# A change to a kernel

A Trainium2 kernel in raw Bass. Each change is traced through the code before it is run; then its result is given, and at the end why.

## The inputs

The reference program's inputs, by name, type and shape:

~~~text
x: float32 [1250, 1024]
src: int32 [41250]
dst: int32 [41250]
edge_weight: float32 [41250]
L0_gnn_bias: float32 [1024]
L0_mix_W_qkv: float32 [1024, 3072]
L0_mix_qn_w: float32 [1024]
L0_mix_kn_w: float32 [1024]
L0_mix_W_out: float32 [1024, 1024]
L0_mix_b_out: float32 [1024]
L0_ffn_norm_scale: float32 [1024]
L0_ffn_gate_w: float32 [1024, 8]
L0_ffn_gate_b: float32 [8]
L0_ffn_mlp1_w: float32 [8, 1024, 512]
L0_ffn_mlp1_b: float32 [8, 512]
L0_ffn_mlp2_w: float32 [8, 256, 1024]
L0_ffn_mlp2_b: float32 [8, 1024]
~~~

## The kernel

This version passes the check below. Parts that the changes do not touch are left out, as marked.

~~~python
from contextlib import ExitStack
import concourse.bass as bass
from concourse import mybir
F32 = mybir.dt.float32
F16 = mybir.dt.float16
I32 = mybir.dt.int32
U32 = mybir.dt.uint32
ALU = mybir.AluOpType
ACT = mybir.ActivationFunctionType
AX = mybir.AxisListType
ENG = mybir.EngineType
P = 128
N, D = 1250, 1024
TT = 125
NT = N // TT
KT = D // P
# ... lines 17 to 20 left out
BIAS = 2 * HID + D
# ... lines 22 to 25 left out
WINDOWS = D // WIN
# ... lines 27 to 35 left out
PIECE = 2048
# ... lines 37 to 44 left out
SX = 32.0
# ... lines 46 to 52 left out
A_AT = 40000
B_AT = A_AT + 65536
C_AT = B_AT + 32768
S_AT = C_AT + 32768
TOP = 212800
def build_gps_layer(nc, x, edges, gnn_bias, w_qkv, qn_w, kn_w, w_flat, b_out,
# ... lines 59 to 63 left out
    with ExitStack() as ctx:
# ... lines 65 to 68 left out
        sem = lambda name: ctx.enter_context(nc.semaphore(name))
        def view(at, shape, dt=F32):
            size = 2 if dt == F16 else 4
            n = 1
            for s in shape:
                n *= s
            assert at % 4 == 0 and at + n * size <= TOP, (at, shape)
            v = arena[:, at // 4:at // 4 + -(-n * size // 4)]
            if dt != F32:
                v = v.bitcast(dt)
            v = v[:, 0:n]
            if len(shape) == 2:
                v = v.rearrange("p (a b) -> p a b", a=shape[0])
            if len(shape) == 3:
                v = v.rearrange("p (a b c) -> p a b c", a=shape[0], b=shape[1])
            return v
        class Place:
            def __init__(self, at, end):
                self.at, self.end = at, end
            def __call__(self, shape, dt=F32):
# ... lines 89 to 91 left out
                v = view(self.at, shape, dt)
                self.at += -(-n // 32) * 32
                assert self.at <= self.end, (self.at, self.end)
                return v
        S = Place(S_AT, TOP)
        ident = S([P])
        ones = S([P])
        upper = S([P])
        zeros = S([P], F16)
        col_iota = S([P, 2], F16)
# ... lines 102 to 108 stand in the diff
        one_hot_at = S.at
# ... lines 110 to 115 stand in the diff
        wkv = view(A_AT, [2, KT, 2048], F16)
        ut = view(A_AT, [KT, N])
        ut16 = view(A_AT, [KT, 2 * NT // 2, AW], F16)
# ... lines 119 to 122 left out
        after_q = tail.at
        wq = [wq_first, tail([2, KT, P], F16)]
        acc_lo_part = [tail([8 * P], F16) for _ in range(6)]
        tail.at = after_q + 4 * KT * P
# ... lines 127 to 130 left out
        w_acc = view(C_AT, [WINDOWS * P])
        C = Place(C_AT, S_AT)
        edges_all = view(C_AT, [9 * P + 6], I32)
        src_i = C([3, P], I32); dst_i = C([3, P], I32)
        ew = C([3, P]); prev_i = C([3, 2], I32)
        assert C.at == C_AT + 9 * P * 4 + 32
# ... lines 137 to 142 left out
        step_iota = C([STEPS])
        win_pick = C([3, STEPS])
        win_f = C([STEPS])
# ... lines 146 to 152 stand in the diff
        vt_ = [B([PAIRS, 130], F16) for _ in range(2)]
        junk = B([512], F16)
        xs = [B([D]) for _ in range(2)] + xs_late
        B.at = B_AT + 2 * PIECE * 4
        acc_lo_part += [B([8 * P], F16) for _ in range(2)]
        wo = view(B_AT, [2, KT, D], F16)
        acc_hi_part = view(table_at, [WINDOWS // 8, 8 * P], F16)
        T = Place(table_at, TOP)
        xm = [T([D]) for _ in range(2)]
        tm = [T([D]) for _ in range(2)]
        xn2 = T([D])
# ... lines 164 to 167 left out
        after_quarter = T.at
        bias_b = T([D]); scale_b = T([D])
# ... lines 170 to 178 left out
        C = Place(C_AT, S_AT)
        bias = C([3 * BIAS])
# ... lines 181 to 185 left out
        rows = [T2([D]) for _ in range(2)]
        row_idx = [T2([1], I32) for _ in range(2)]
        rowT = [T2([2, KT, P], F16) for _ in range(2)]
        ysb = [T2([D]) for _ in range(2)]
# ... lines 190 to 200 left out
        place_hot = R([2 * NT, P], F16); block_token = R([2 * NT, BLOCKS], F16); block_hot = R([2 * NT, BLOCKS])
        R2 = Place(A_AT, A_AT + 40000)
        block_p = R2([2, 2 * NT, BLOCKS], F16); p_hl = R2([2, 2 * NT], F16)
# ... lines 204 to 212 stand in the diff
        part_out = [sem(f"part_out{h}") for h in range(2)]
# ... lines 214 to 220 stand in the diff
        dve_step = sem("dve_step"); act_step = sem("act_step"); pool_step = sem("pool_step")
        kv_zero = sem("kv_zero"); kvn_ready = sem("kvn_ready"); kvt_psum = sem("kvt_psum"); kvt_hi = sem("kvt_hi"); kvt_ready = sem("kvt_ready")
        qk_ready = sem("qk_ready"); q_sq = sem("q_sq"); m_mm = sem("m_mm"); m_hi = sem("m_hi"); m_done = sem("m_done")
# ... lines 224 to 253 left out
        START = 1
# ... lines 255 to 257 left out
            def done(self, ins):
                self.n += 1
                ins.then_inc(self.s, 1)
                self.eng.wait_ge(self.s, self.base + self.n)
# ... lines 262 to 275 left out
        kv_rows = w_qkv.rearrange("(k p) c -> p k c", p=P)
        def wkv_part(l, m):
# ... lines 278 to 285 stand in the diff
            return list(range(a, a + HALVES_OF[i]))
        def half_rows(ref, n):
# ... lines 288 to 290 left out
        Q_AT = {}
        for u in range(11):
            if u in (1, 3, 5, 7, 9, 10):
                Q_AT[u, "mid"] = KV_GROUPS + len(Q_AT)
            Q_AT[u, "end"] = KV_GROUPS + len(Q_AT)
        assert len(Q_AT) == Q_GROUPS
# ... lines 297 to 319 left out
        def _(sp):
            def load_x(i):
                if i >= 4:
                    sp.wait_ge(xt_psum, 2 * (i - 3))
# ... lines 324 to 332 stand in the diff
            load_wkv(2)
# ... lines 334 to 347 stand in the diff
                    sp.wait_ge(wkv_lo, 8)
                else:
# ... lines 350 to 357 left out
            def load_wq(t, h):
                if t > 0:
                    sp.wait_ge(q_mm, 6 * t + 3 * h - 3)
                for hl in range(2):
                    sp.dma_start(wq[h][:, hl].rearrange("p k c -> p (k c)"), split_dram[hl, t, :, h * D:(h + 1) * D]).then_inc(wq_in[h], 16)
            def load_wo(hl):
                for m in range(N_PIECE_O):
                    sp.dma_start(wo[:, hl, 2 * m:2 * m + 2, :], split_dram[hl, N_PIECE_Q + m].rearrange("p (k c) -> p k c", c=D)).then_inc(wo_in[hl], 16)
            def load_wg():
                for half in range(2):
                    for hl in range(2):
                        sp.dma_start(wg[:, hl, :, half * 512:half * 512 + 512],
                                     wg_dram[hl].rearrange("(k p c) -> p k c", p=P, c=D)[:, :, half * 512:half * 512 + 512]).then_inc(wg_in[half], 16)
            for i in range(NT):
                for n in halves(i):
                    if n == 2 * EARLY - 1:
                        sp.wait_ge(kv_mm, 4 * NT)
# ... lines 375 to 386 left out
            sp.wait_ge(kv_used, START + NT)
# ... lines 388 to 450 left out
            def load_bias(e, s):
                at = e % 3 * BIAS
                sp.dma_start(bias[:, at:at + 2 * HID], mlp1_b[e * 2 * HID:(e + 1) * 2 * HID].partition_broadcast(P)).then_inc(s, 16)
                sp.dma_start(bias[:, at + 2 * HID:at + BIAS], mlp2_b[e * D:(e + 1) * D].partition_broadcast(P)).then_inc(s, 16)
# ... lines 455 to 467 left out
            sp.wait_ge(gate_done, START + NT)
# ... lines 469 to 475 left out
            for e in range(3, E):
                done = sp.value_load(base_i[0:1, e - 2:e - 1], min_val=1, max_val=BLOCKS)
                sp.wait_ge(y_ready, START + done)
# ... lines 479 to 484 left out
        def _(pool):
            st = Steps(pool, pool_step)
            for s in (at_done,):
                pool.sem_inc(s, START)
# ... lines 489 to 499 left out
            pool.memset(zeros, 0.0).then_inc(consts, 1)
# ... lines 501 to 504 left out
            pool.wait_ge(kv_mm, 4 * NT)
            pool.memset(kvn, 0.0).then_inc(kv_zero, 1)
            pool.wait_ge(kv_used, START + NT)
# ... lines 508 to 512 left out
            def attend_lo(j, g, unit):
                pool.wait_ge(at_hi, unit + 1)
                pool.tensor_tensor(ut16[:, j, bass.ds(2 * g + 1, 1), :].rearrange("p o n -> p (o n)"), att[j % 2],
                                   ut16[:, j, bass.ds(2 * g, 1), :].rearrange("p o n -> p (o n)"), ALU.subtract).then_inc(at_done, 1)
# ... lines 517 to 519 left out
            pool.tensor_tensor(bias_b, bias_b, tm[1], ALU.add).then_inc(mixc_ready, 1)
            pool.wait_ge(mixc_ready, 1)
            def mix_in(i, h, t):
                pool.wait_ge(xm_in[h], 32 * (t + 1))
                pool.tensor_tensor(xm[h][0:TT], xm[h][0:TT], bias_b[0:TT], ALU.add).then_inc(xb_ready, 1)
            def mix_out(i, h):
                pool.wait_ge(t_ready, i + 1)
                pool.tensor_tensor(xm[h][0:TT], xm[h][0:TT], xn2[0:TT], ALU.add).then_inc(base_ready, 1)
# ... lines 528 to 554 left out
            for e in range(E - 1):
                for c, at in enumerate(([o // 2 for o in slot_off], [0, BIAS, 2 * BIAS])):
                    pool.memset(moves[:, c, e:e + 1], float(at[(e + 1) % 3] - at[e % 3])).then_inc(route_iota, 1)
# ... lines 558 to 565 left out
            def add_block(b, s):
# ... lines 567 to 572 left out
                pool.indirect_dma_start(out=out, out_offset=bass.IndirectOffsetOnAxis(ap=to_idx[s], axis=0), in_=ysb[s], in_offset=None,
                                        compute_op=ALU.add).then_inc(y_added, 16)
# ... lines 575 to 591 left out
        def _(pe):
            for s in (kv_used, gate_mm):
                pe.sem_inc(s, START)
            pe.wait_ge(consts, 11)
            rows_of = [P, P, LAST_ROWS]
            def first_counts():
                pe.wait_ge(table_step, 1)
                for r in range(3):
                    for q in range(r):
                        pe.matmul(bank[7][:, r:r + 1], ones[0:rows_of[q], :], n_win[0:rows_of[q], q:q + 1], start=(q == 0), stop=False)
                    mm = pe.matmul(bank[7][:, r:r + 1], upper[0:rows_of[r], :], n_win[0:rows_of[r], r:r + 1], start=(r == 0), stop=True)
                mm.then_inc(table_mm, 1)
# ... lines 604 to 609 left out
            def xt_half(i, half):
                o = bank[xt_bank(i, half)]
                for k in range(4):
                    mm = pe.transpose(o[:, k * TT:(k + 1) * TT], xs[i % 4][0:TT, (4 * half + k) * P:(4 * half + k + 1) * P], ident[0:TT, 0:TT])
                mm.then_inc(xt_psum, 1)
            def kv_unit(i, b, c0):
                for k in range(KT):
                    for n, (l, r) in enumerate(((0, 0), (0, 1), (1, 0))):
                        mm = pe.matmul(bank[b][0:TT, :], xt[:, l, k, tok(i)], wkv[:, r, k, c0:c0 + 512],
                                       start=(k == 0 and n == 0), stop=(k == KT - 1 and n == 2))
                mm.then_inc(kv_mm, 1)
            def kv_sums():
                for p in range(PAIRS):
                    for l, r in ((0, 0), (0, 1), (1, 0)):
                        mm = pe.matmul(bank[3 + p // 3][:, (p % 3) * 130:(p % 3) * 130 + 129], kt_[l][0:TT, p * P:(p + 1) * P],
                                       vt_[r][0:TT, p, 0:129], start=False, stop=False, skip_group_check=True)
                mm.then_inc(kv_used, 1)
# ... lines 627 to 631 left out
            def steps(n, zero_with, slot=None):
# ... lines 633 to 636 left out
                pe.wait_ge(acc_done, START + n)
                for half in range(2):
                    pe.matmul(bank[6 + half], zeros, zero_with, start=True, stop=False, skip_group_check=True)
                for j in range(G):
                    lo, key_hi, key_lo = (one_hot[h][:, m, :].rearrange("p (a k j) -> p a k j", a=G // 2, j=2)[:, j // 2, :, j % 2] for m in range(3))
                    o = windows[:, bass.ds(slot[j], P)]
# ... lines 643 to 660 stand in the diff
            pe.wait_ge(wkv_lo, 8)
            pe.wait_ge(kw_ready, 2)
            kv_unit(0, 1, 1536)
            any_kv = wkv[:, 0, 0, 0:512]
            pe.wait_ge(xt_done, 4)
            kv_unit(1, 0, 0)
            for b in range(3):
# ... lines 668 to 686 stand in the diff
            for i in range(2, NT):
                n = 4 * (i - 2)
                pe.wait_ge(xt_done, 2 * i + 2)
                kv_unit(i, 0, 0)
                slot = step_slots(n)
                pe.wait_ge(v_lo, 2 * i)
                kv_sums()
                steps(n, any_kv, slot)
# ... lines 695 to 701 stand in the diff
                steps(n + 2, any_kv)
                if i + 1 < NT:
                    pe.wait_ge(xt_done, 2 * i + 3)
                    xt_half(i + 1, 1)
                pe.wait_ge(kw_ready, 2 * i + 2)
                kv_unit(i, 1, 1536)
# ... lines 708 to 724 left out
            def sums_of_squares(g):
                pe.wait_ge(q_split, START + 3 * (KT - 1) + g + 1)
                pe.matmul(bank[SQUARES[g]][:, 0:GRP[g][1]], ones, qss[:, g, 0:GRP[g][1]], start=True, stop=True).then_inc(eps_mm, 1)
            def attend_unit(j, g, unit, early=False):
                if early:
                    pe.wait_ge(eps_ready, 1)
                if unit >= 2:
                    pe.wait_ge(at_f, START + unit - 1)
                pe.matmul(bank[unit_bank(unit)][:, 0:AW], head_mask, ut[:, j, g * AW:(g + 1) * AW], start=True, stop=True).then_inc(at_mm, 1)
            any_x = xt[:, 0, 0, 0:512]
            def q_units(t, first=False, last=False):
                for u in range(6):
# ... lines 737 to 740 left out
                    pe.wait_ge(q_evac, START + 6 * t + (max(u - 2, 0) if isinstance(t, int) and t == 0 else u - 2))
# ... lines 742 to 781 left out
            pe.wait_ge(acc_done, START + GROUPS)
            pe.wait_ge(wg_in[0], 32)
            pe.wait_ge(q_evac, START + 3 * KT)
# ... lines 785 to 791 left out
            pe.wait_ge(at_f, START + 4)
# ... lines 793 to 798 left out
            pe.wait_ge(at_done, START + PAIRS)
# ... lines 800 to 802 left out
            def mix_tile(i, h, t, attend=True):
# ... lines 804 to 808 left out
                if h == 0:
                    pe.wait_ge(at_done, START + PAIRS * (t + 1))
# ... lines 811 to 822 left out
            def gate_logits(i):
                pe.wait_ge(tt_done, 2 * (i + 1))
                pe.wait_ge(gate_done, START + i)
# ... lines 826 to 869 left out
            def down(b):
                off = pe.value_load(blk_i[0:1, bass.ds(b, 1)], min_val=0, max_val=TOP // 2 - 12288)
                pe.wait_ge(a_done, b + 1)
                pe.wait_ge(y_ready, START + b)
# ... lines 874 to 902 left out
        def _(act_e):
            a_ = act_e
            st = Steps(a_, act_step)
            for s in (q_evac,):
                a_.sem_inc(s, START)
            a_.wait_ge(consts, 11)
            a_.activation(tiny[:, 7:8], eps_x, ACT.Sqrt)
# ... lines 910 to 920 stand in the diff
                    a_.wait_ge(wkv_lo, 8)
                a_.wait_ge(stage_in[n % 2], 16 * (n // 2 + 1))
# ... lines 923 to 932 stand in the diff
                a_.activation(vt_[0][0:TT, 4 * c:4 * c + 4, 0:P], bank[2 - c][0:TT, :].rearrange("p (a b) -> p a b", b=P),
                              ACT.Copy, scale=tiny[0:TT, 4:5]).then_inc(v_hi, 1)
# ... lines 935 to 1004 stand in the diff
                    a_.activation(kvt[:, 0, 4 * b * P:4 * (b + 1) * P], bank[3 + b][:, :], ACT.Copy).then_inc(kvt_hi, 1)
            def fold_hi(n):
                k, half = divmod(n, 2)
                a_.wait_ge(m_mm, n + 1)
                a_.activation(wo[:, 0, k, half * 512:half * 512 + 512], bank[fold_bank(n)][:, :], ACT.Copy, scale=FOLD).then_inc(m_hi, 1)
            a_.wait_ge(qk_ready, 1)
            def acc_part_hi(k):
                a_.activation(acc_hi_part[:, k, :], w_acc[:, k * D:(k + 1) * D], ACT.Copy).then_inc(acc_hi, 1)
            def eps_part(g):
# ... lines 1014 to 1016 left out
                a_.activation(eps_row[:, GRP[g][0]:sum(GRP[g])], bank[SQUARES[g]][:, 0:GRP[g][1]], ACT.Sqrt, bias=eps_den, scale=64e-12 / D).then_inc(eps_ready, 1)
            def attend_hi(j, g, unit):
                a_.wait_ge(at_f, START + unit + 1)
                a_.activation(ut16[:, j, 2 * g, :], att[j % 2], ACT.Copy).then_inc(at_hi, 1)
            def q_turn(t, first=False, last=False):
                for u in range(6):
# ... lines 1023 to 1027 left out
                    a_.wait_ge(q_split, START + max(6 * t + u - 1, 0))
                    a_.activation(usq[u % 2][:, 0:n], bank[u % 3][:, 0:n], ACT.Square, scale=1.0 / (SX * SW)).then_inc(q_sq, 1)
                    a_.activation(ut[:, 2 * t + h, a:a + n], bank[u % 3][:, 0:n], ACT.Relu, scale=ks_sum[:, 2 * t + h:2 * t + h + 1]).then_inc(q_evac, 1)
# ... lines 1031 to 1039 left out
                    for k in splits(6 * t + u):
                        if k == 0:
                            a_.wait_ge(acc_done, START + GROUPS)
# ... lines 1043 to 1049 left out
            def mix_sqrt(i, h):
                a_.wait_ge(stat2_ready, 2 * i + 1)
                a_.activation(ln_sd[0:TT, h, :], ln_mv[0:TT, h, 1:2], ACT.Sqrt, bias=eps_b[0:TT]).then_inc(sd2_ready, 1)
                a_.wait_ge(stat2_ready, 2 * i + 2)
                a_.activation(tiny[0:TT, 1:2], tiny[0:TT, 0:1], ACT.Sqrt, bias=eps_t[0:TT], scale=1.0 / (ST * ST)).then_inc(sd2_ready, 1)
            def tt_copy(i):
                a_.wait_ge(tt_psum, i + 1)
                a_.wait_ge(gate_mm, START + i)
                for b in range(2):
                    a_.activation(tt[:, 4 * b:4 * b + 4, :], bank[4 + b][:, 0:4 * TT].rearrange("p (k n) -> p k n", n=TT), ACT.Copy).then_inc(tt_done, 1)
            def quarter_split(q):
# ... lines 1061 to 1063 left out
                a_.activation(quarter_part[q % 2][:, 0, :], quarter[q % 2], ACT.Copy, scale=SW).then_inc(quarter_hi, 1)
# ... lines 1065 to 1092 left out
            def row_hi(b, s, first=False):
# ... lines 1094 to 1096 left out
                for q in range(2):
                    a_.activation(rowT[s][:, 0, 4 * q:4 * q + 4, :], bank[2 + 2 * s + q][:, :].rearrange("p (k n) -> p k n", n=P), ACT.Copy).then_inc(rt_hi, 1)
            def act_hi(b):
                a_.wait_ge(at_psum, b + 1)
                a_.wait_ge(y_mm, b)
                a_.activation(actT[:, 0, :, :], bank[7][:, 0:2 * P].rearrange("p (k n) -> p k n", n=P), ACT.Copy).then_inc(a_hi, 1)
            def sigmoid(b):
                a_.wait_ge(glu_ready, b + 1)
                a_.wait_ge(act_ready, b)
                a_.activation(sg, glu, ACT.Sigmoid, scale=1.702).then_inc(sg_ready, 1)
            def scale_y(b, s):
                a_.wait_ge(y_ready, START + b + 1)
                a_.activation(ysb[s], ysb[s], ACT.Copy, scale=p_of[:, bass.ds(b, 1)]).then_inc(y_scaled, 1)
# ... lines 1110 to 1129 left out
        def _(v):
            st = Steps(v, dve_step)
            for s in (at_f, gate_done, y_ready, acc_done, q_split):
                v.sem_inc(s, START)
            v.wait_ge(consts, 11)
            flat = lambda a: a.rearrange("p a b -> p (a b)")
            def window_counts():
                v.wait_ge(table_in, 16)
                st.done(v.tensor_scalar(flat(hi_i), flat(src_i), 7, None, ALU.logical_shift_right))
                st.done(v.tensor_copy(flat(hi_f), flat(hi_i)))
                st.done(v.tensor_scalar(flat(hi_i), flat(src_i), P - 1, None, ALU.bitwise_and))
                v.tensor_copy(flat(lo_c), flat(hi_i))
                v.tensor_scalar(flat(big), flat(hi_f), float(D // P), 16384.0, ALU.is_ge, ALU.mult)
                st.done(v.tensor_copy(flat(key_c), flat(dst_i)))
                st.done(v.scalar_tensor_tensor(flat(key_c), flat(key_c), float(D // P), flat(hi_f), ALU.mult, ALU.add))
                st.done(v.tensor_tensor(flat(key_c), flat(key_c), flat(big), ALU.add))
                for c, col in ((0, 0), (1, P - 1)):
                    ins = v.tensor_scalar(ends_i[:, :, c], dst_i[:, :, col], 4, None, ALU.logical_shift_right)
                st.done(ins)
                st.done(v.tensor_scalar(prev_w, prev_i[:, :, 1], 4, None, ALU.logical_shift_right))
                st.done(v.tensor_scalar(w_prev, prev_w, float(WINDOWS - 1), 1.0, ALU.min, ALU.add))
                st.done(v.tensor_scalar(w_first, ends_i[:, :, 0], float(WINDOWS - 1), None, ALU.min))
                st.done(v.tensor_tensor(w_first, w_first, w_prev, ALU.min))
                st.done(v.tensor_scalar(w_last, ends_i[:, :, 1], float(WINDOWS - 1), None, ALU.min))
                v.scalar_tensor_tensor(n_win, w_last, 1.0, w_first, ALU.add, ALU.subtract).then_inc(table_step, 1)
            def window_picks():
# ... lines 1156 to 1159 left out
                for r in range(3):
                    st.done(v.tensor_scalar(pick[:, r, :], step_iota, first[:, r:r + 1], None, ALU.is_ge))
                    st.done(v.scalar_tensor_tensor(pick[:, r, :], step_iota, past[:, r:r + 1], pick[:, r, :], ALU.is_lt, ALU.mult))
                    ins = v.scalar_tensor_tensor(win_pick[:, r, :], step_iota, shift[:, r:r + 1], pick[:, r, :], ALU.add, ALU.mult)
# ... lines 1164 to 1168 left out
            def read_keys():
# ... lines 1170 to 1172 left out
                v.tensor_tensor(wlo, wsc, whi16, ALU.subtract)
                st.done(v.tensor_scalar(base_f, by_group(win_f)[:, :, 0], float(WINDOWS - G), None, ALU.min))
                v.tensor_scalar(base_at, base_f, float(P), None, ALU.mult)
                st.done(v.tensor_tensor(by_group(slot_f0), by_group(win_f), base_f.unsqueeze(2).to_broadcast([P, GROUPS + 2, G]), ALU.subtract))
                v.tensor_scalar(slot_at, slot_f0, 0.0, float(P), ALU.max, ALU.mult)
                v.wait_ge(table_mm, 5)
# ... lines 1179 to 1196 stand in the diff
                                xt[:, 0, 4 * half:4 * half + 4, tok(i)], ALU.subtract).then_inc(xt_done, 1)
            def wkv_part_lo(m):
                v.wait_ge(wkv_hi, m + 1)
                v.scalar_tensor_tensor(wkv_part(1, m), wide_part(m), SW, wkv_part(0, m), ALU.mult, ALU.subtract).then_inc(wkv_lo, 1)
            pairs_of = lambda a: a.rearrange("p (a k j) -> p a k j", a=G // 2, j=2)
            columns = col_iota.unsqueeze(1).to_broadcast([P, G // 2, P, 2])
            def make(n):
                s = n % 2
                cols = lambda a: a[:, n * G:(n + 1) * G].rearrange("p (a j) -> p a j", j=2).unsqueeze(2).to_broadcast([P, G // 2, P, 2])
                key_hot = pairs_of(one_hot[s][:, 1, :])
                v.tensor_tensor(key_hot, columns, cols(key16), ALU.is_equal).then_inc(hot_key, 1)
                v.tensor_tensor(pairs_of(one_hot[s][:, 0, :]), columns, cols(lo16), ALU.is_equal)
                v.wait_ge(hot_key, 2 * n + 1)
                v.tensor_tensor(pairs_of(one_hot[s][:, 2, :]), key_hot, cols(wlo), ALU.mult).then_inc(hot_key, 1)
                v.wait_ge(hot_key, 2 * n + 2)
                v.tensor_tensor(key_hot, key_hot, cols(whi16), ALU.mult).then_inc(hot_ready, 1)
            def accumulate(n):
                s = n % 2
                _, at = nc.values_load_multi_w_load_instructions(
                    base_at[0:1, bass.ds(n, 1)], engines=(ENG.DVE,), min_val=0, max_val=(WINDOWS - G) * P,
                    skip_runtime_bounds_check_because="the table clips the first window of a group to WINDOWS - G")
# ... lines 1218 to 1319 stand in the diff
                v.wait_ge(kv_used, START + NT)
                for b in range(3):
# ... lines 1322 to 1325 left out
                st.done(v.reciprocal(ks_inv, ks_sum))
# ... lines 1327 to 1329 left out
                for b in range(3):
                    n = min(3, PAIRS - 3 * b)
                    for r0 in (0, 64):
                        ins = v.tensor_tensor(kvn[r0:r0 + 64, 3 * b:3 * b + n, r0:r0 + 64],
                                              bank[3 + b][r0:r0 + 64, 0:390].rearrange("p (a b) -> p a b", b=130)[:, 0:n, r0:r0 + 64],
                                              ks_inv[r0:r0 + 64, 3 * b:3 * b + n].unsqueeze(2).to_broadcast([64, n, 64]), ALU.mult)
# ... lines 1336 to 1342 left out
            def fold_lo(n):
# ... lines 1344 to 1346 left out
                v.scalar_tensor_tensor(wo[:, 1, k, c], bank[fold_bank(n)][:, :], FOLD, wo[:, 0, k, c], ALU.mult, ALU.subtract).then_inc(m_done, 1)
            def acc_part_lo(k):
                v.wait_ge(acc_hi, k + 1)
                v.tensor_tensor(acc_lo_part[k], w_acc[:, k * D:(k + 1) * D], acc_hi_part[:, k, :], ALU.subtract).then_inc(acc_lo, 1)
            def q_unit(t, u):
# ... lines 1352 to 1354 left out
                v.wait_ge(q_split, START + 6 * t + u)
                v.tensor_tensor(qss[:, g, 0:n], qss[:, g, 0:n], usq[u % 2][:, 0:n], ALU.add).then_inc(q_split, 1)
            def attend_unit(j, g, unit):
# ... lines 1358 to 1362 left out
                if unit >= 2:
                    v.wait_ge(at_done, START + unit - 1)
                st.done(v.tensor_tensor(a, o[:, 0:AW], eps_row[:, cols], ALU.add))
                st.done(v.reciprocal(a, a))
                v.scalar_tensor_tensor(a, ut[:, j, cols], SQ, a, ALU.mult, ALU.mult).then_inc(at_f, 1)
            def q_turn(t, first=False, last=False):
# ... lines 1369 to 1375 stand in the diff
                    if first and u == 3:
                        kvt_lo()
# ... lines 1378 to 1392 left out
            def add_half(i, h, half):
# ... lines 1394 to 1397 left out
                v.scalar_tensor_tensor(xm[h][0:TT, c], o[0:TT, :], 1.0 / (SX * SW), xm[h][0:TT, c], ALU.mult, ALU.add).then_inc(x1_half, 1)
            def mix_norm(i, t, h):
# ... lines 1400 to 1403 left out
                v.bn_aggr(ln_mv[0:TT, h, :], ln_st[0:TT, h, :]).then_inc(stat2_ready, 1)
                v.wait_ge(sd2_ready, 2 * i + 1)
                st.done(v.reciprocal(ln_rs[0:TT, h, :], ln_sd[0:TT, h, :]))
                v.tensor_scalar(tiny[0:TT, 0:1], ln_mv[0:TT, h, 1:2], ln_rs[0:TT, h, :], ln_rs[0:TT, h, :], ALU.mult, ALU.mult).then_inc(stat2_ready, 1)
                v.wait_ge(base_ready, i)
                v.tensor_scalar(xn2[0:TT], xm[h][0:TT], ln_mv[0:TT, h, 0:1], ln_rs[0:TT, h, :], ALU.subtract, ALU.mult).then_inc(xn2_ready, 1)
# ... lines 1410 to 1413 left out
                v.scalar_tensor_tensor(tm[h][0:TT], xn2[0:TT], tiny[0:TT, 2:3], scale_b[0:TT], ALU.mult, ALU.mult).then_inc(t_ready, 1)
            def gate(i):
                v.wait_ge(gate_mm, START + i + 1)
                v.scalar_tensor_tensor(logits[0:TT, bass.ds(i, 1), :].rearrange("p a b -> p (a b)"), bank[6][0:TT, 0:E], 1.0 / ST, gate_bias[0:TT],
                                       ALU.mult, ALU.add).then_inc(gate_done, 1)
            def quarter_split(q):
                v.wait_ge(quarter_hi, q + 1)
                v.scalar_tensor_tensor(quarter_part[q % 2][:, 1, :], quarter[q % 2], SW, quarter_part[q % 2][:, 0, :], ALU.mult, ALU.subtract).then_inc(quarter_lo, 1)
# ... lines 1422 to 1466 left out
            v.wait_ge(gate_done, START + NT)
# ... lines 1468 to 1474 left out
            v.tensor_tensor(pe_[0:TT], top_v[0:TT, :, 1], top_v[0:TT, :, 0], ALU.subtract).then_inc(route_exp, 1)
# ... lines 1476 to 1479 left out
            v.tensor_tensor(flat(both[0:TT]), flat(oh[0][0:TT]), flat(oh[1][0:TT]), ALU.add).then_inc(route_mm, 1)
# ... lines 1481 to 1523 left out
            v.tensor_scalar(tok_of, bank[4][:, 0:BLOCKS], -1.0, 0.0, ALU.add, ALU.max).then_inc(tokens_ready, 1)
# ... lines 1525 to 1545 left out
            def swiglu(b):
                at = v.value_load(bias_i[0:1, bass.ds(b, 1)], min_val=0, max_val=2 * BIAS)
                v.wait_ge(h_mm, b + 1)
                v.scalar_tensor_tensor(hb, bank[6][:, :], 1.0 / (ST * SW), bias[:, bass.ds(at, 2 * HID)], ALU.mult, ALU.add).then_inc(h_evac, 1)
# ... lines 1550 to 1556 left out
                v.scalar_tensor_tensor(act, lin, SX, sg, ALU.mult, ALU.mult).then_inc(act_ready, 1)
            def act_lo(b):
                v.wait_ge(a_hi, b + 1)
                v.tensor_tensor(actT[:, 1, :, :], bank[7][:, 0:2 * P].rearrange("p (k n) -> p k n", n=P), actT[:, 0, :, :], ALU.subtract).then_inc(a_done, 1)
            def evac_y(b, s):
                at = v.value_load(bias_i[0:1, bass.ds(b, 1)], min_val=0, max_val=2 * BIAS)
# ... lines 1563 to 1630 left out
~~~

## The check

Each version is built for the chip and then run in the instruction-level simulator with its race detector on. The run must end, and the outputs must be finite and agree with the reference within bounds. A version can fail by a data race, a semaphore race, a deadlock, NaN or inf, wrong values, a read of memory that it has not written, or a refusal by the build. The simulator fills memory that was never written with NaN and refuses most reads of bytes that still belong to an earlier tile.

## Change 1, to the kernel above

~~~diff
--- before.py
+++ after.py
@@ -102,7 +102,7 @@
         eps_x = S([1]); eps_k = S([1]); eps_den = S([1]); eps_b = S([1]); eps_t = S([1])
         qnw = S([KT])
         ks_sum = S([PAIRS]); ks_inv = S([PAIRS])
-        ln_st = S([2, 12]); ln_mv = S([2, 2]); ln_sd = S([2, 1]); ln_rs = S([2, 1]); tiny = S([8])
+        ln_st = S([2, 12]); ln_mv = S([2, 2]); ln_sd = S([2, 1]); ln_rs = S([2, 1]); tiny = S([8]); row_st = S([2, 8])
         table_at = S.at
         key16 = S([STEPS], F16); lo16 = S([STEPS], F16); whi16 = S([STEPS], F16); wlo = S([STEPS], F16)
         slot_at = S([STEPS], I32); base_at = S([GROUPS + 2], I32)
@@ -110,6 +110,7 @@
         one_hot = [S([3, G * P], F16) for _ in range(2)]
         stage_at = S.at
         stage = [S([HALF]) for _ in range(2)]
+        xs_late_at = S.at
         xs_late = [S([D]) for _ in range(2)]
         wq_first = S([2, KT, P], F16)
         xt = view(XNT_AT, [2, KT, N], F16)
@@ -146,7 +147,7 @@
         wsc = C([STEPS])
         B = Place(B_AT, C_AT)
         part = [B([2, HALF], F16) for _ in range(2)]
-        wide = [view(one_hot_at, [PIECE]), view(stage_at, [PIECE]), view(B_AT, [PIECE])]
+        wide = [view(one_hot_at, [PIECE]), view(stage_at, [PIECE]), view(B_AT, [PIECE]), view(xs_late_at, [PIECE])]
         knw = B([D])
         kw = B([512])
         kt_ = [B([D], F16) for _ in range(2)]
@@ -204,9 +205,9 @@
         prob = R([2, NT]); pe_ = R([NT]); pden = R([NT]); idx_f = R([NT, E])
         passed = sem("passed"); table_in = sem("table_in"); consts = sem("consts")
         x_in = [sem(f"x_in{b}") for b in range(4)]
-        xn_ready = sem("xn_ready"); stat_ready = sem("stat_ready"); sd_ready = sem("sd_ready")
+        xn_first = sem("xn_first"); xn_ready = sem("xn_ready"); row_sum = sem("row_sum"); row_mean = sem("row_mean"); row_sq = sem("row_sq"); row_var = sem("row_var"); row_sd = sem("row_sd"); row_rs = sem("row_rs"); stat_ready = sem("stat_ready"); sd_ready = sem("sd_ready")
         xt_psum = sem("xt_psum"); xt_hi = sem("xt_hi"); xt_done = sem("xt_done")
-        wide_in = [sem(f"wide_in{b}") for b in range(3)]
+        wide_in = [sem(f"wide_in{b}") for b in range(4)]
         wkv_hi = sem("wkv_hi"); wkv_lo = sem("wkv_lo")
         stage_in = [sem(f"stage_in{h}") for h in range(2)]
         part_hi = sem("part_hi"); piece_done = sem("piece_done")
@@ -214,7 +215,7 @@
         table_mm = sem("table_mm"); table_step = sem("table_step"); table_read = sem("table_read"); table_done = sem("table_done")
         knw_in = sem("knw_in"); qn_in = sem("qn_in"); qn_ready = sem("qn_ready"); acc_zero = sem("acc_zero")
         t_whole = sem("t_whole");
-        kv_mm = sem("kv_mm"); k_sq = sem("k_sq"); kw_ready = sem("kw_ready"); k_hi = sem("k_hi")
+        kv_mm = sem("kv_mm"); k_sq = sem("k_sq"); kw_ready = sem("kw_ready"); k_hi = sem("k_hi"); k_lo = sem("k_lo")
         k_ss = sem("k_ss"); k_sd = sem("k_sd"); k_rs = sem("k_rs"); v_hi = sem("v_hi")
         v_lo = sem("v_lo"); kv_used = sem("kv_used")
         hot_ready = sem("hot_ready"); hot_key = sem("hot_key"); step_mm = sem("step_mm"); acc_done = sem("acc_done")
@@ -278,8 +279,8 @@
             q, below = divmod(m, 2)
             return wkv[:, l, 4 * below:4 * below + 4, q * 512:(q + 1) * 512]
         def wide_part(m):
-            return wide[m % 3].rearrange("p (k c) -> p k c", k=4)
-        HALVES_OF = [0, 6, 5, 5, 5, 5, 5, 5, 4, 4]
+            return wide[m % 4].rearrange("p (k c) -> p k c", k=4)
+        HALVES_OF = [0, 4] + [5] * (NT - 2)
         assert sum(HALVES_OF) == 2 * EARLY
         def halves(i):
             a = sum(HALVES_OF[0:i])
@@ -324,9 +325,9 @@
                 tile_dma(sp, xs[i % 4], x_rows[i], x_in[i % 4])
             def load_wkv(m):
                 q, below = divmod(m, 2)
-                if m >= 3:
-                    sp.wait_ge(wkv_lo, m - 2)
-                sp.dma_start(wide_part(m), kv_rows[:, 4 * below:4 * below + 4, D + q * 512:D + (q + 1) * 512]).then_inc(wide_in[m % 3], 16)
+                if m >= 4:
+                    sp.wait_ge(wkv_lo, m - 3)
+                sp.dma_start(wide_part(m), kv_rows[:, 4 * below:4 * below + 4, D + q * 512:D + (q + 1) * 512]).then_inc(wide_in[m % 4], 16)
             load_x(0)
             load_wkv(0)
             load_wkv(1)
@@ -334,14 +335,11 @@
             load_x(1)
             sp.dma_start(edges_all, edges).then_inc(table_in, 16)
             sp.dma_start(knw, kn_w.partition_broadcast(P)).then_inc(knw_in, 16)
-            load_wkv(3)
-            load_wkv(4)
-            load_x(2)
-            load_wkv(5)
-            load_x(3)
-            for m in (6, 7):
+            for m in range(3, KT):
                 load_wkv(m)
-            load_x(4)
+            sp.wait_ge(wkv_lo, KT)
+            for i in (2, 3, 4):
+                load_x(i)
             sp.dma_start(qnw, qn_w).then_inc(qn_in, 16)
             def ask(n):
                 if n < 2:
@@ -643,18 +641,17 @@
                     pe.matmul(o, key_hi, lo, start=False, stop=False, skip_group_check=True)
                     mm = pe.matmul(o, key_lo, lo, start=False, stop=False, skip_group_check=True)
                 mm.then_inc(step_mm, 1)
-            pe.wait_ge(xn_ready, 1)
+            pe.wait_ge(xn_first, 1)
             xt_half(0, 0)
             xt_half(0, 1)
             pe.wait_ge(xt_done, 2)
             pe.wait_ge(wkv_lo, 2)
             kv_unit(0, 0, 0)
-            first_counts()
             pe.wait_ge(wkv_lo, 4)
             kv_unit(0, 1, 512)
             pe.wait_ge(wkv_lo, 6)
             kv_unit(0, 2, 1024)
-            pe.wait_ge(xn_ready, 2)
+            pe.wait_ge(xn_ready, 1)
             pe.wait_ge(kw_ready, 1)
             xt_half(1, 0)
             xt_half(1, 1)
@@ -668,19 +665,20 @@
                 pe.matmul(bank[3 + b][:, :], zeros, any_kv, start=True, stop=False, skip_group_check=True)
             pe.wait_ge(v_lo, 2)
             kv_sums()
+            first_counts()
+            kv_unit(1, 1, 512)
+            pe.wait_ge(xn_ready, 2)
+            pe.wait_ge(kw_ready, 3)
+            xt_half(2, 0)
             pe.wait_ge(table_step, 2)
             table_column(3, 7)
             table_column(2, 6)
-            kv_unit(1, 1, 512)
+            kv_unit(1, 2, 1024)
+            pe.wait_ge(xt_done, 5)
+            xt_half(2, 1)
             pe.wait_ge(table_read, 1)
             table_column(0, 6)
             table_column(1, 7)
-            pe.wait_ge(xn_ready, 3)
-            pe.wait_ge(kw_ready, 3)
-            xt_half(2, 0)
-            kv_unit(1, 2, 1024)
-            pe.wait_ge(xt_done, 5)
-            xt_half(2, 1)
             pe.wait_ge(kw_ready, 4)
             kv_unit(1, 1, 1536)
             pe.wait_ge(table_done, 1)
@@ -695,7 +693,7 @@
                 kv_unit(i, 1, 512)
                 steps(n + 1, any_kv)
                 if i + 1 < NT:
-                    pe.wait_ge(xn_ready, i + 2)
+                    pe.wait_ge(xn_ready, i + 1)
                     pe.wait_ge(kw_ready, 2 * i + 1)
                     xt_half(i + 1, 0)
                 kv_unit(i, 2, 1024)
@@ -910,11 +908,31 @@
             def xt_hi_half(i, half):
                 a_.wait_ge(xt_psum, 2 * i + half + 1)
                 a_.activation(xt[:, 0, 4 * half:4 * half + 4, tok(i)], bank[xt_bank(i, half)][:, 0:4 * TT].rearrange("p (k n) -> p k n", n=TT), ACT.Copy).then_inc(xt_hi, 1)
-            def ln_sqrt(i):
-                a_.wait_ge(stat_ready, i + 1)
-                a_.activation(ln_sd[0:TT, i % 2, :], ln_mv[0:TT, i % 2, 1:2], ACT.Sqrt, bias=eps_x[0:TT], scale=1.0 / (SX * SX)).then_inc(sd_ready, 1)
+            def first_sqrt():
+                a_.wait_ge(stat_ready, 1)
+                a_.activation(ln_sd[0:TT, 0, :], ln_mv[0:TT, 0, 1:2], ACT.Sqrt, bias=eps_x[0:TT], scale=1.0 / (SX * SX)).then_inc(sd_ready, 1)
+            def row_sums(i):
+                b, st_ = i % 4, row_st[0:TT, i % 2, :]
+                a_.wait_ge(x_in[b], 32 * (i // 4 + 1))
+                a_.activation(xs[b][0:TT], xs[b][0:TT], ACT.Copy, accum_out=st_[:, 0:1]).then_inc(row_sum, 1)
+                a_.wait_ge(row_sum, i)
+                a_.activation(st_[:, 1:2], st_[:, 0:1], ACT.Copy, scale=-1.0 / D).then_inc(row_mean, 1)
+                a_.wait_ge(row_mean, i)
+                for half in range(2):
+                    if half == 1:
+                        a_.wait_ge(row_sq, 2 * i - 1)
+                    a_.activation(junk[0:TT], xs[b][0:TT, half * 512:half * 512 + 512], ACT.Square, bias=st_[:, 1:2],
+                                  accum_out=st_[:, 2 + half:3 + half]).then_inc(row_sq, 1)
+            def row_root(i):
+                st_ = row_st[0:TT, i % 2, :]
+                a_.wait_ge(row_var, i)
+                a_.activation(st_[:, 5:6], st_[:, 4:5], ACT.Sqrt, bias=eps_x[0:TT], scale=1.0 / (D * SX * SX)).then_inc(row_sd, 1)
+            def row_norm(i):
+                b, st_ = i % 4, row_st[0:TT, i % 2, :]
+                a_.wait_ge(row_rs, i)
+                a_.activation(xs[b][0:TT], xs[b][0:TT], ACT.Identity, bias=st_[:, 7:8], scale=st_[:, 6:7]).then_inc(xn_ready, 1)
             def wkv_part_hi(m):
-                a_.wait_ge(wide_in[m % 3], 16 * (m // 3 + 1))
+                a_.wait_ge(wide_in[m % 4], 16 * (m // 4 + 1))
                 a_.activation(wkv_part(0, m), wide_part(m), ACT.Copy, scale=SW).then_inc(wkv_hi, 1)
             def piece_hi(n):
                 if n < 2:
@@ -923,10 +941,12 @@
                 if n >= 2:
                     a_.wait_ge(part_out[n % 2], 32 * (n // 2))
                 a_.activation(part[n % 2][:, 0, :], stage[n % 2], ACT.Copy, scale=SW).then_inc(part_hi, 1)
-            def k_half(i, c):
+            def k_square(i, c):
                 a_.wait_ge(kv_mm, 4 * i + c + 1)
                 a_.activation(junk[0:TT], bank[c][0:TT, :], ACT.Square, accum_out=tiny[0:TT, c:c + 1]).then_inc(k_sq, 1)
+            def k_relu(i, c):
                 a_.wait_ge(kw_ready, 2 * i + c + 1)
+                a_.wait_ge(kv_used, START + i)
                 a_.activation(kt_[0][0:TT, c * 512:(c + 1) * 512], kw[0:TT], ACT.Relu).then_inc(k_hi, 1)
             def v_half(i, c):
                 a_.wait_ge(kv_mm, 4 * i + 3 + c)
@@ -935,70 +955,87 @@
             def k_root(i):
                 a_.wait_ge(k_ss, i + 1)
                 a_.activation(tiny[0:TT, 3:4], tiny[0:TT, 2:3], ACT.Sqrt, bias=eps_k[0:TT], scale=2.0 ** -20).then_inc(k_sd, 1)
-            ln_sqrt(0)
+            first_sqrt()
             wkv_part_hi(0)
             for half in range(2):
                 xt_hi_half(0, half)
             for m in (1, 2):
                 wkv_part_hi(m)
-            ln_sqrt(1)
-            for m in (3, 4):
-                wkv_part_hi(m)
-            k_half(0, 0)
-            for m in (5, 6):
-                wkv_part_hi(m)
-            k_half(0, 1)
+            row_sums(1)
+            wkv_part_hi(3)
+            row_root(1)
+            wkv_part_hi(4)
+            row_norm(1)
+            k_square(0, 0)
+            wkv_part_hi(5)
+            k_relu(0, 0)
+            wkv_part_hi(6)
+            k_square(0, 1)
             wkv_part_hi(7)
+            k_relu(0, 1)
             k_root(0)
-            ln_sqrt(2)
             for half in range(2):
                 xt_hi_half(1, half)
             a_.wait_ge(k_rs, 1)
             for c in range(2):
                 v_half(0, c)
+            row_sums(2)
+            row_root(2)
+            row_norm(2)
+            def zero_sums(k):
+                a_.activation(w_acc[:, k * D:(k + 1) * D].rearrange("p (a b) -> p a b", b=P), zeros.unsqueeze(1).to_broadcast([P, KT, P]), ACT.Copy).then_inc(acc_zero, 1)
             hs = halves(1)
+            k_square(1, 0)
+            k_relu(1, 0)
+            row_sums(3)
             for n in hs[0:2]:
                 piece_hi(n)
-            k_half(1, 0)
+            a_.wait_ge(row_sq, 6)
+            k_square(1, 1)
+            k_relu(1, 1)
+            k_root(1)
+            xt_hi_half(2, 0)
+            row_root(3)
+            a_.wait_ge(k_rs, 2)
+            v_half(1, 0)
             for n in hs[2:4]:
                 piece_hi(n)
-            k_half(1, 1)
-            k_root(1)
-            for n in hs[4:6]:
-                piece_hi(n)
-            xt_hi_half(2, 0)
-            a_.wait_ge(k_rs, 2)
-            v_half(1, 0)
             xt_hi_half(2, 1)
-            ln_sqrt(3)
+            row_norm(3)
             a_.wait_ge(table_done, 1)
-            def zero_sums(k):
-                a_.activation(w_acc[:, k * D:(k + 1) * D].rearrange("p (a b) -> p a b", b=P), zeros.unsqueeze(1).to_broadcast([P, KT, P]), ACT.Copy).then_inc(acc_zero, 1)
             for k in range(2):
                 zero_sums(k)
             v_half(1, 1)
             for k in range(2, KT):
                 zero_sums(k)
+            piece_hi(halves(2)[0])
             for i in range(2, NT):
-                n, hs = 4 * (i - 2), halves(i)
-                k_half(i, 0)
-                piece_hi(hs[0])
-                k_half(i, 1)
+                hs = halves(i)
+                k_square(i, 0)
+                k_relu(i, 0)
+                piece_hi(hs[1])
+                if i + 2 < NT:
+                    row_sums(i + 2)
+                    a_.wait_ge(row_sq, 2 * (i + 2))
+                k_square(i, 1)
+                k_relu(i, 1)
                 k_root(i)
-                piece_hi(hs[1])
+                if i + 2 < NT:
+                    row_root(i + 2)
                 if i + 1 < NT:
                     xt_hi_half(i + 1, 0)
+                piece_hi(hs[2])
                 a_.wait_ge(k_rs, i + 1)
                 v_half(i, 0)
-                piece_hi(hs[2])
                 if i + 1 < NT:
                     xt_hi_half(i + 1, 1)
                 piece_hi(hs[3])
                 if i + 2 < NT:
-                    ln_sqrt(i + 2)
+                    row_norm(i + 2)
                 v_half(i, 1)
-                for m in hs[4:]:
-                    piece_hi(m)
+                piece_hi(hs[4])
+                if i + 1 < NT:
+                    piece_hi(halves(i + 1)[0])
             def kvt_copy():
                 a_.wait_ge(kvt_psum, 1)
                 for b in range(2):
@@ -1179,18 +1216,24 @@
                 v.scalar_tensor_tensor(key16, win_f, -float(P), bank[6][:, 0:STEPS], ALU.mult, ALU.add)
                 v.tensor_copy(lo16, bank[7][:, 0:STEPS]).then_inc(table_done, 1)
                 v.wait_ge(table_done, 1)
-            def stats(i):
-                b, h = i % 4, i % 2
-                v.wait_ge(x_in[b], 32 * (i // 4 + 1))
-                v.bn_stats(ln_st[0:TT, h, 0:6], xs[b][0:TT, 0:512])
-                st.done(v.bn_stats(ln_st[0:TT, h, 6:12], xs[b][0:TT, 512:1024]))
+            def first_norm():
+                v.wait_ge(x_in[0], 32)
+                v.bn_stats(ln_st[0:TT, 0, 0:6], xs[0][0:TT, 0:512])
+                st.done(v.bn_stats(ln_st[0:TT, 0, 6:12], xs[0][0:TT, 512:1024]))
                 apart(v)
-                v.bn_aggr(ln_mv[0:TT, h, :], ln_st[0:TT, h, :]).then_inc(stat_ready, 1)
-            def norm(i):
-                b, h = i % 4, i % 2
-                v.wait_ge(sd_ready, i + 1)
-                st.done(v.reciprocal(ln_rs[0:TT, h, :], ln_sd[0:TT, h, :]))
-                v.tensor_scalar(xs[b][0:TT], xs[b][0:TT], ln_mv[0:TT, h, 0:1], ln_rs[0:TT, h, :], ALU.subtract, ALU.mult).then_inc(xn_ready, 1)
+                v.bn_aggr(ln_mv[0:TT, 0, :], ln_st[0:TT, 0, :]).then_inc(stat_ready, 1)
+                v.wait_ge(sd_ready, 1)
+                st.done(v.reciprocal(ln_rs[0:TT, 0, :], ln_sd[0:TT, 0, :]))
+                v.tensor_scalar(xs[0][0:TT], xs[0][0:TT], ln_mv[0:TT, 0, 0:1], ln_rs[0:TT, 0, :], ALU.subtract, ALU.mult).then_inc(xn_first, 1)
+            def row_variance(i):
+                st_ = row_st[0:TT, i % 2, :]
+                v.wait_ge(row_sq, 2 * i)
+                v.tensor_tensor(st_[:, 4:5], st_[:, 2:3], st_[:, 3:4], ALU.add).then_inc(row_var, 1)
+            def row_scale(i):
+                st_ = row_st[0:TT, i % 2, :]
+                v.wait_ge(row_sd, i)
+                st.done(v.reciprocal(st_[:, 6:7], st_[:, 5:6]))
+                v.tensor_tensor(st_[:, 7:8], st_[:, 1:2], st_[:, 6:7], ALU.mult).then_inc(row_rs, 1)
             def xt_lo_half(i, half):
                 v.wait_ge(xt_hi, 2 * i + half + 1)
                 v.tensor_tensor(xt[:, 1, 4 * half:4 * half + 4, tok(i)], bank[xt_bank(i, half)][:, 0:4 * TT].rearrange("p (k n) -> p k n", n=TT),
@@ -1218,102 +1261,115 @@
                 v.wait_ge(step_mm, n + 1)
                 v.wait_ge(acc_done, START + n)
                 v.tensor_tensor(w_acc[:, bass.ds(at[0], G * P)], windows[:, :], w_acc[:, bass.ds(at[0], G * P)], ALU.add).then_inc(acc_done, 1)
+            def accumulate_make(n):
+                accumulate(n)
                 if n + 2 < GROUPS:
                     make(n + 2)
             def piece_lo(n):
                 h = n % 2
                 v.wait_ge(part_hi, n + 1)
                 v.scalar_tensor_tensor(part[h][:, 1, :], stage[h], SW, part[h][:, 0, :], ALU.mult, ALU.subtract).then_inc(piece_done, 1)
-            def k_half(i, c):
+            def k_weighted(i, c):
                 v.wait_ge(k_sq, 2 * i + c + 1)
+                if i + c > 0:
+                    v.wait_ge(k_lo, 2 * i + c)
                 v.scalar_tensor_tensor(kw[0:TT], bank[c][0:TT, :], 1.0 / SW, knw[0:TT, c * 512:(c + 1) * 512], ALU.mult, ALU.mult).then_inc(kw_ready, 1)
+            def k_low(i, c):
                 v.wait_ge(k_hi, 2 * i + c + 1)
-                st.done(v.scalar_tensor_tensor(kt_[1][0:TT, c * 512:(c + 1) * 512], kw[0:TT], 0.0, kt_[0][0:TT, c * 512:(c + 1) * 512], ALU.max, ALU.subtract))
+                v.scalar_tensor_tensor(kt_[1][0:TT, c * 512:(c + 1) * 512], kw[0:TT], 0.0, kt_[0][0:TT, c * 512:(c + 1) * 512], ALU.max, ALU.subtract).then_inc(k_lo, 1)
             def v_half(i, c):
                 v.wait_ge(v_hi, 2 * i + c + 1)
                 v.scalar_tensor_tensor(vt_[1][0:TT, 4 * c:4 * c + 4, 0:P], bank[2 - c][0:TT, :].rearrange("p (a b) -> p a b", b=P),
                                        tiny[0:TT, 4:5], vt_[0][0:TT, 4 * c:4 * c + 4, 0:P], ALU.mult, ALU.subtract).then_inc(v_lo, 1)
+            def k_sum():
+                v.tensor_tensor(tiny[0:TT, 2:3], tiny[0:TT, 0:1], tiny[0:TT, 1:2], ALU.add).then_inc(k_ss, 1)
             def norm_of_k(i):
-                v.tensor_tensor(tiny[0:TT, 2:3], tiny[0:TT, 0:1], tiny[0:TT, 1:2], ALU.add).then_inc(k_ss, 1)
                 v.wait_ge(k_sd, i + 1)
                 st.done(v.reciprocal(tiny[0:TT, 4:5], tiny[0:TT, 3:4]))
                 st.done(v.tensor_scalar(tiny[0:TT, 5:6], tiny[0:TT, 4:5], SX * SW, None, ALU.mult))
                 st.done(v.tensor_scalar(vt_[0][0:TT, :, P], ones[0:TT, 0:PAIRS], tiny[0:TT, 5:6], None, ALU.mult))
                 v.scalar_tensor_tensor(vt_[1][0:TT, :, P], ones[0:TT, 0:PAIRS], tiny[0:TT, 5:6], vt_[0][0:TT, :, P], ALU.mult, ALU.subtract).then_inc(k_rs, 1)
-            stats(0)
-            norm(0)
+            first_norm()
             wkv_part_lo(0)
             for half in range(2):
                 xt_lo_half(0, half)
-            wkv_part_lo(1)
-            stats(1)
-            wkv_part_lo(2)
-            norm(1)
-            window_counts()
-            for m in (3, 4):
+            for m in (1, 2):
                 wkv_part_lo(m)
+            row_variance(1)
+            wkv_part_lo(3)
+            row_scale(1)
+            wkv_part_lo(4)
             v.wait_ge(knw_in, 16)
-            k_half(0, 0)
-            for m in (5, 6):
-                wkv_part_lo(m)
-            k_half(0, 1)
+            k_weighted(0, 0)
+            wkv_part_lo(5)
+            k_low(0, 0)
+            wkv_part_lo(6)
+            k_weighted(0, 1)
+            k_sum()
             wkv_part_lo(7)
+            k_low(0, 1)
             norm_of_k(0)
-            stats(2)
             for half in range(2):
                 xt_lo_half(1, half)
-            norm(2)
             for c in range(2):
                 v_half(0, c)
+            window_counts()
+            row_variance(2)
+            k_weighted(1, 0)
+            row_scale(2)
+            k_low(1, 0)
             window_picks()
+            row_variance(3)
             hs = halves(1)
-            for n in hs[0:2]:
-                piece_lo(n)
-            v.wait_ge(kv_used, START + 1)
-            k_half(1, 0)
+            k_weighted(1, 1)
+            k_sum()
+            piece_lo(hs[0])
+            k_low(1, 1)
+            norm_of_k(1)
+            row_scale(3)
+            xt_lo_half(2, 0)
+            piece_lo(hs[1])
             read_windows()
+            v_half(1, 0)
             for n in hs[2:4]:
                 piece_lo(n)
-            k_half(1, 1)
-            norm_of_k(1)
-            for n in hs[4:6]:
-                piece_lo(n)
+            xt_lo_half(2, 1)
             read_keys()
-            xt_lo_half(2, 0)
             make(0)
-            stats(3)
-            v_half(1, 0)
-            xt_lo_half(2, 1)
-            norm(3)
+            v_half(1, 1)
             make(1)
-            v_half(1, 1)
             v.wait_ge(acc_zero, KT)
             for i in range(2, NT):
                 n, hs = 4 * (i - 2), halves(i)
-                v.wait_ge(kv_used, START + i)
-                k_half(i, 0)
+                k_weighted(i, 0)
+                piece_lo(hs[0])
+                k_low(i, 0)
                 accumulate(n)
-                piece_lo(hs[0])
-                k_half(i, 1)
+                make(n + 2)
+                if i + 2 < NT:
+                    row_variance(i + 2)
+                k_weighted(i, 1)
+                k_sum()
+                piece_lo(hs[1])
+                k_low(i, 1)
+                accumulate(n + 1)
                 norm_of_k(i)
-                accumulate(n + 1)
+                if i + 2 < NT:
+                    row_scale(i + 2)
                 if i + 1 < NT:
                     xt_lo_half(i + 1, 0)
-                piece_lo(hs[1])
+                make(n + 3)
+                piece_lo(hs[2])
                 v_half(i, 0)
                 accumulate(n + 2)
-                if i + 2 < NT:
-                    stats(i + 2)
-                piece_lo(hs[2])
                 if i + 1 < NT:
                     xt_lo_half(i + 1, 1)
-                if i + 2 < NT:
-                    norm(i + 2)
+                make(n + 4)
                 piece_lo(hs[3])
                 v_half(i, 1)
                 accumulate(n + 3)
-                for m in hs[4:]:
-                    piece_lo(m)
+                make(n + 5)
+                piece_lo(hs[4])
             v.wait_ge(qn_in, 16)
             v.tensor_scalar(qnw, qnw, 1.0 / SW, None, ALU.mult).then_inc(qn_ready, 1)
             def key_sums():
@@ -1369,7 +1425,7 @@
                 for u in range(6):
                     for at in ("mid", "end"):
                         if (6 * t + u, at) in Q_AT:
-                            accumulate(Q_AT[6 * t + u, at])
+                            accumulate_make(Q_AT[6 * t + u, at])
                     if last and u >= 4:
                         attend_unit(2 * u - 8, 0, 2 * u - 8)
                     q_unit(t, u)
~~~

### Trace

1. The diff, in order.
 - `row_st = S([2, 8])`: 64 bytes in S; everything from `table_at` moves up.
 - `xs_late_at` and a fourth `wide` view over `xs_late`; `wide_in` grows to four; `wide_part`, `load_wkv` and `wkv_part_hi` go modulo 4.
 - New semaphores `xn_first`, `row_sum`, `row_mean`, `row_sq`, `row_var`, `row_sd`, `row_rs`, `k_lo`.
 - `HALVES_OF` becomes `[0, 4] + [5] * 8`.
 - SP: `load_x(2..4)` move behind `wkv_lo >= KT`.
 - PE: `first_counts` moves after `kv_sums()`; `xn_ready` thresholds drop by one; table columns move; banks 0, 1, 2, 6, 7.
 - ACT: `ln_sqrt` gives way to `first_sqrt`, `row_sums`, `row_root`, `row_norm`; `k_half` splits into `k_square` and `k_relu`; the issue order is rewritten.
 - DVE: `stats`/`norm` become `first_norm`, `row_variance`, `row_scale`; `k_half` splits into `k_weighted` and `k_low`; `k_sum` leaves `norm_of_k`; the order is rewritten.
 - `accumulate` loses its `make`; `accumulate_make` serves `q_turn`.

2. Fourth wide buffer. `xs_late` is two tiles of 1024 floats, 8192 bytes; `PIECE` is 2048 floats, 8192 bytes, so it ends where `wq_first` begins. It holds m = 3 and m = 7. Can `load_x(2)` or `load_x(3)` land on a piece still being read? `sp.wait_ge(wkv_lo, KT)` with KT = 8 stands before them, and `wkv_part_lo(7)` is the eighth increment. Reuse: m = 4 waits `wkv_lo >= 1`, m = 7 waits 4; each names the low split of m - 4. Closed.

3. `HALVES_OF` sum: 0 + 4 + 8·5 = 44; the old list 6 + 5·7 + 8 − … adds as 6+5+5+5+5+5+5+4+4 = 44 as well. The assertion holds. Pieces for i = 1: `hs[0:2]` and `hs[2:4]` on both ACT and DVE; in the loop ACT issues five per tile, the first one a tile ahead, and DVE takes `hs[0]` to `hs[4]`.

4. `row_st` and `junk`. Does the second Square overwrite `junk` with no order? For row 1, half 1 waits `row_sq >= 1`, which half 0 raises; for row 2 it waits 3, for row 9 it waits 17. `k_square(0, 0)` follows `row_root(1)`, whose `row_var >= 1` comes from a DVE instruction behind `row_sq >= 2`. `k_square(1, 1)` has `a_.wait_ge(row_sq, 6)` in front. The sum reaches its reader through `row_sum >= i`, the mean through `row_mean >= i`. These are same-engine dependences that do have waits.

5. The k split. `k_weighted(i, c)` waits `k_lo >= 2i + c`, so `kw` is not rewritten before `k_low` has read it, and `k_low` itself waits `k_hi`, which covers the ScalarE read. `kt_[0]` is guarded by `kv_used >= START + i`, and `kt_[1]` and the normaliser columns of `vt_` follow through `k_hi`. `k_sum` runs after `k_weighted(i, 1)`, which waited `k_sq >= 2i + 2`. No overwrite here.

6. Row 1, start-up order. ACT: `row_sums(1)`, `wkv_part_hi(3)`, `row_root(1)`, `wkv_part_hi(4)`, `row_norm(1)`, `k_square(0, 0)`. DVE: `row_variance(1)`, `wkv_part_lo(3)`, `row_scale(1)`, `wkv_part_lo(4)`, `k_weighted(0, 0)`. `row_root(1)` needs `row_var` 1, given before `wkv_part_lo(3)`; `row_norm(1)` needs `row_rs` 1, given by `row_scale(1)`, which needs only `row_sd` 1 and `wkv_hi` 4 ahead of it. Both are supplied. `k_weighted(0, 0)` stands after `row_scale(1)`, so row 1 passes.

7. Row 2, the same two queues. ACT after `v_half(0, c)`:
 `row_sums(2)`, `row_root(2)`, `row_norm(2)`, then `k_square(1, 0)`, `k_relu(1, 0)`, `row_sums(3)`.
 DVE after `v_half(0, c)`:
 `window_counts()`, `row_variance(2)`, `k_weighted(1, 0)`, `row_scale(2)`, `k_low(1, 0)`.
 Here `k_weighted` stands before `row_scale`, the reverse of row 1. Which value does each wait for?

8. `row_norm(2)` has `a_.wait_ge(row_rs, i)`, i.e. `row_rs >= 2`. The only increments of `row_rs` are the last instruction of each `row_scale`; `row_scale(1)` made it 1, and `row_scale(2)` would make it 2.
 `k_weighted(1, 0)` has `v.wait_ge(k_sq, 2 * i + c + 1)`, i.e. `k_sq >= 3`. The only increments are in `k_square`; `k_square(0, 0)` and `k_square(0, 1)` made it 2, and the third is `k_square(1, 0)`.
 On ACT, `k_square(1, 0)` stands behind `row_norm(2)`. On DVE, `row_scale(2)` stands behind `k_weighted(1, 0)`.

9. Could either queue step past its wait? The Trainium skill (PSUM page) states that the ScalarE and VectorE queues are strict FIFO, so the later instruction does not overtake. No START offset helps: `k_sq` and `row_rs` are in none of the printed `sem_inc` lists (DVE: `at_f, gate_done, y_ready, acc_done, q_split`; ACT: `q_evac`). ACT holds at `row_rs` 1, DVE at `k_sq` 2, on every schedule.

10. Is that point reached? `row_sums(2)` needs x tile 2, loaded after `wkv_lo` 8, which DVE gives in `wkv_part_lo(7)`. `row_variance(2)` needs `row_sq` 4, supplied by `row_sums(2)`; `row_root(2)` needs `row_var` 2, supplied. PE goes on through `kv_unit(1, 0, 0)`, `kv_sums()` on `v_lo` 2, `first_counts` on `table_step` 1 and `kv_unit(1, 1, 512)`, then stops at `xn_ready >= 2`, which is `row_norm(2)`'s own increment. PE therefore cannot break the cycle.

11. Remaining places. The loop order for i = 2: ACT issues `row_norm(4)` after `row_root(4)` and `k_square(2, 1)`, and DVE issues `row_scale(4)` after `k_weighted(2, 1)`, which is consistent. `first_counts` on bank 7 is later than before; `xt_bank` is left out, so its bank use cannot be checked. S growth is 64 bytes, and its total cannot be formed.

12. Forecast: a two-engine cycle, ACT at `row_norm(2)` and DVE at `k_weighted(1, 0)`, certain on every schedule and early, before any output is written. The earlier hazards examined in steps 2, 4 and 5 close by printed waits, so the stall should be what is met first.

Verdict before the run: it deadlocks (chance of passing: 3 in 100).

### Result

The version deadlocked.

~~~text
DeadlockException: Deadlock detected!
simulate(): machine quiescent with 9 timeline(s) still parked — deadlock:
  Core 0: ACT waits for DVE, DVE waits for ACT.
  The program has branches, so an instruction said to be still to come may never run.
  Core 0: ACT is stuck at I-9132 (Activation, kernel.py:933): row_rs (Sem114) is 1 and must be >= 2. DVE I-10175 (TensorTensor, kernel.py:1236) would add 1, but comes 3 instructions after I-10170, where DVE is stuck; 7 more instructions would add to it.
  Core 0: DVE is stuck at I-10170 (EventSemaphore, just before kernel.py:1276): k_sq (Sem142) is 2 and must be >= 3. ACT I-9134 (Activation, kernel.py:946) would add 1, but comes 1 instruction after I-9132, where ACT is stuck; 17 more instructions would add to it.
  Core 0: PL is stuck at I-810 (Memset, kernel.py:504): kv_mm (Sem141) is 6 and must be >= 40. PE I-1363 (Matmult, kernel.py:616) would add 1, but comes 34 instructions after I-1328, where PE is stuck; 33 more instructions would add to it.
  Core 0: SP is stuck at I-87 (DMACopy, kernel.py:353): piece_done (Sem129) is 0 and must be >= 1. DVE I-10206 (TensorScalarPtr, kernel.py:1271) would add 1, but comes 21 instructions after I-10170, where DVE is stuck; 43 more instructions would add to it.
  Core 0: PE is stuck at I-1328 (EventSemaphore, just before kernel.py:611): xn_ready (Sem108) is 1 and must be >= 2. ACT I-9132 (Activation, kernel.py:933) would add 1, but ACT is stuck at it; 7 more instructions would add to it.
~~~

## Trying a fix

Step 8 found this cycle: ACT's I-9132 is `row_norm(2)`, `row_rs` 1 against 2; DVE's I-10170 opens `k_weighted(1, 0)`, `k_sq` 2 against 3. Issuing `row_scale(2)` first, as row 1 does, frees both; moving `row_norm(2)` would delay PE's input.

~~~diff
--- before.py
+++ after.py
@@ -1316,6 +1316,6 @@
             window_counts()
             row_variance(2)
+            row_scale(2)
             k_weighted(1, 0)
-            row_scale(2)
             k_low(1, 0)
             window_picks()
~~~

`row_scale(2)` needs only `row_sd` 2, which `row_root(2)` raises before `row_norm(2)`; `row_rs` then reaches 2 and ACT goes on to `k_square(1, 0)`. No count or space changes. The printed orders of row 3 and the loop have no such inversion. What remains is what the stall hid: the timing of later x loads in left-out SP lines, the table banks, and races never reached. A pass is likely but not sure. Chance of passing: 80 in 100.

The patched version passed the check.

The run confirms that the two-line swap removes the deadlock and that no second fault in this check stood behind it; the patched version was not run on a chip. The patch cures the fault and adds no wait: `k_weighted(1, 0)` needs `k_square(1, 0)`, which stands behind `row_norm(2)` on ACT and so needs `row_scale(2)` first in any case. The x loads that the forecast doubted rest on left-out lines. The other place to break the cycle is on ACT, with `row_norm(2)` behind `k_square(1, 0)`; that order was not run.

## Why change 1 failed

The deciding rule is from a skill page: the Trainium skill's PSUM page says that the ScalarE and VectorE queues are strict FIFO, so neither engine's later instruction can overtake the one that waits.

In the original kernel all of the normalisation except the square root ran on DVE, and `norm(2)` stood ahead of `k_half(1, 0)`; ACT supplied only `ln_sqrt(2)` and did not wait there for a scale.

By that queue rule and the printed counts a chip would hang as well (not run).

The trace in hindsight. Steps 7 to 9 decided it, and they hold: two opposite issue orders on two in-order queues. Step 10 also placed PE correctly.

Step 3 is false in "6 + 5·7 + 8 − …": the old list has six fives, so 6 + 30 + 8 = 44. The conclusion, 44 in both lists, stands.

Step 11 left `xt_bank` and the S total open because their lines are left out. The patched version, which differs from the failing one only in this order, settles both for this check.

To carry over. When a step moves to another engine, or two in-order queues are reordered, list both queues side by side for each hand-unrolled start-up row and for the loop, and check that no wait stands ahead of an increment that the other engine needs before it can satisfy that wait. Row 1 being in the right order did not vouch for row 2.
